# Gated context mixing, then a ternary-weight feed-forward layer with quantized activations

A Trainium2 kernel in raw Bass, and a series of changes to it. Each change is traced through the code, then its result is given.

The kernel takes 16 token tiles of 128 rows and 512 columns through a tanh-gated context step, normalizations and a SiLU-gated feed-forward layer of width 1408. Five queues run side by side: sync issues the loads and stores, gpsimd does affine, normalizing and rounding steps, and the scalar, vector and tensor engines do activations, reductions and matmuls. Each weight is divided by its mean absolute value, rounded by `round_w` into the low fp16 half of its own word, transposed in groups through two PSUM banks of `ps_tr`, and copied into `wT` as -1, 0 or 1. Activations are rounded by adding `ROUND`, which places 1536 plus the integer in the low half-word, and the copy out of PSUM removes `OFFSET`. Counting semaphores written by hand order every producer and consumer, so each engine's printed call order and each wait count decide correctness.

## The inputs

The reference program's inputs, by name, type and shape:

~~~text
x: float32 [4, 512, 512]
ctx_512: float32 [4, 512, 128]
g_xattn: float32 [1]
g_ffn: float32 [1]
L0_xattn_W: float32 [1, 256]
L0_xattn_b: float32 [1]
L0_ffn_w1: float32 [1408, 512]
L0_ffn_w2: float32 [1408, 512]
L0_ffn_w3: float32 [512, 1408]
~~~

## The kernel

This version passes the check below.

~~~python
from contextlib import ExitStack
import concourse.bass as bass
from concourse import mybir
ALU = mybir.AluOpType
ACT = mybir.ActivationFunctionType
F32 = mybir.dt.float32
F16 = mybir.dt.float16
AX_X = mybir.AxisListType.X
P = 128
BANK = 512
LN_EPS = 1e-5
RMS_EPS = 1e-6
QUANT_EPS = 1e-5
QMAX = 127.0
OFFSET = 1536.0
ROUND = float(2 ** 23 + 0x406600)
TINY = float(2.0 ** -24)
HUGE = float(2.0 ** 24)
PRE = 3
XQ = 6
AHEAD = 3
FIRST = 6
def flamingo_gated_ffn(nc, x, ctx_in, g_xattn, g_ffn, W, b, w1, w2, w3, out):
    B, N, D = x.shape
    DC = ctx_in.shape[2]
    H = w1.shape[0]
    T = B * N // P
    TB = N // P
    KD = D // P
    KH = H // P
    CHUNKS = [(c, min(c + BANK, H)) for c in range(0, H, BANK)]
    NC = len(CHUNKS)
    WCOUNT = float(H * D)
    x_t = x.rearrange("b (t p) d -> (b t) p d", p=P)
    out_t = out.rearrange("b (t p) d -> (b t) p d", p=P)
    ctx_t = ctx_in.rearrange("b (t p) d -> b p t d", p=P)
    w_t = [w1.rearrange("(t p) d -> p t d", p=P), w2.rearrange("(t p) d -> p t d", p=P),
           w3.rearrange("(t p) h -> p t h", p=P)]
    W_ROWS = [KH, KH, KD]
    PIECES = [[(0, 3), (3, 6), (6, 9), (9, 11)], [(0, 3), (3, 6), (6, 9), (9, 11)],
              [(0, 1), (1, 2), (2, 3), (3, 4)]]
    NP = 4
    GROUPS = [(j, min(j + 2, KH)) for j in range(0, KH, 2)]
    NG = len(GROUPS)
    W_STEPS = [NG, NG, NP]
    DVE_GROUPS = [[], [], []]
    POOL_GROUPS = [[n for n in range(W_STEPS[w]) if n not in DVE_GROUPS[w]] for w in range(3)]
    ABS_DVE = [[2, 3], [3], [2, 3]]
    ABS_ACT = [[k for k in range(NP) if k not in ABS_DVE[w]] for w in range(3)]
    OUT_DVE = [[], [], []]
    OUT_ACT = [[n for n in range(NG) if n not in OUT_DVE[w]] for w in range(3)]
    def done_before(pieces, w):
        return sum(len(p) for p in pieces[:w])
    HALVES = [(0, 8), (8, KH)]
    es = ExitStack()
    with es:
        def sb(name, shape, dt=F32):
            return es.enter_context(nc.sbuf_tensor(name, shape, dt))
        def sem(name):
            return es.enter_context(nc.semaphore(name))
        ident16 = sb("ident16", [P, P], F16)
        ident32 = sb("ident32", [P, P])
        ones = sb("ones", [P, P])
        minus_half = sb("minus_half", [P, 2])
        w_cols = sb("w_cols", [P, 2])
        wj_wide = sb("wj_wide", [P, P])
        b_col = sb("b_col", [P, 1])
        g_cols = sb("g_cols", [P, 2])
        t_cols = sb("t_cols", [P, 2])
        t03 = sb("t03", [P, 1])
        t04 = sb("t04", [P, 2])
        sj_wide = sb("sj_wide", [P, B, N])
        si_half = sb("si_half", [P, T])
        x_ring = sb("x_ring", [P, 4, D])
        th_ring = sb("th_ring", [P, 2, D])
        x1_all = sb("x1_all", [P, T, D])
        xn_ring = sb("xn_ring", [P, 4, D])
        xqT = sb("xqT", [P, XQ, KD, P], F16)
        raw_room = sb("raw_room", [P, KH * D])
        raw2 = sb("raw2", [P, KH * D])
        raw3 = sb("raw3", [P, KH * D])
        h_ring = raw_room[:, 0:3 * H].rearrange("p (s h) -> p s h", s=3)
        hqT = raw_room[:, 3 * H:4 * H].bitcast(F16).rearrange("p (s k t) -> p s k t", s=2, k=KH)
        raw = [raw_room[:, :].rearrange("p (t d) -> p t d", d=D), raw2[:, :].rearrange("p (t d) -> p t d", d=D),
               raw3[:, :].rearrange("p (t h) -> p t h", h=H)]
        raw_low = [raw_room[:, :].bitcast(F16).rearrange("p (t d u) -> p t d u", d=D, u=2)[:, :, :, 0],
                   raw2[:, :].bitcast(F16).rearrange("p (t d u) -> p t d u", d=D, u=2)[:, :, :, 0],
                   raw3[:, :].bitcast(F16).rearrange("p (t h u) -> p t h u", h=H, u=2)[:, :, :, 0]]
        wT = [sb("w1T", [P, KD, H], F16), sb("w2T", [P, KD, H], F16), sb("w3T", [P, KH, D], F16)]
        g_ring = sb("g_ring", [P, 4 * H])
        gate = g_ring[:, :].rearrange("p (s h) -> p s h", s=4)
        x1_rows = x1_all[:, :, :].rearrange("p t d -> p (t d)")
        CTX_AT = T * D - T * DC - B * N
        ctx_sb = x1_rows[:, CTX_AT:CTX_AT + T * DC].rearrange("p (t d) -> p t d", d=DC)
        ctxT = x1_rows[:, CTX_AT + T * DC:T * D].rearrange("p (b n) -> p b n", b=B)
        junk = sb("junk", [P, 2, 3 * D], F16)
        junk_x = sb("junk_x", [P, 2, D], F16)
        out_ring = sb("out_ring", [P, 2, D])
        bn = sb("bn", [P, T, 6])
        ln1 = sb("ln1", [P, T, 2])
        ln1_ve = sb("ln1_ve", [P, T])
        ln1_r = sb("ln1_r", [P, T])
        ln1_nu = sb("ln1_nu", [P, T])
        ln1_mn = sb("ln1_mn", [P, T])
        slope = sb("slope", [P, T])
        icept = sb("icept", [P, T])
        x1_sum = sb("x1_sum", [P, T])
        x1_sq = sb("x1_sq", [P, T])
        x1_ve = sb("x1_ve", [P, T])
        rnorm = sb("rnorm", [P, T])
        neg_mean = sb("neg_mean", [P, T])
        x_max = sb("x_max", [P, T])
        x_step = sb("x_step", [P, T])
        x_scale = sb("x_scale", [P, T])
        deq = sb("deq", [P, T, 2])
        h_sq = sb("h_sq", [P, T])
        h_max = sb("h_max", [P, T])
        h_ms = sb("h_ms", [P, T])
        h_r = sb("h_r", [P, T])
        h_floor = sb("h_floor", [P, T])
        h_step = sb("h_step", [P, T])
        h_scale = sb("h_scale", [P, T])
        h_norm_step = sb("h_norm_step", [P, T])
        h_deq = sb("h_deq", [P, T])
        w_abs = sb("w_abs", [P, 3, NP])
        w_tot = sb("w_tot", [P, 3])
        w_step = sb("w_step", [P, 3])
        w_neg = sb("w_neg", [P, 3])
        w_scale = sb("w_scale", [P, 3])
        w3_deq = sb("w3_deq", [P, 1])
        ps = [es.enter_context(nc.psum_tensor(f"ps{i}", [P, BANK], F32)) for i in range(8)]
        ps_gate, ps_up, ps_tr, ps_x, ps_y = ps[0:2], ps[2:4], ps[4:6], ps[6], ps[7]
        ps_tr16 = [t[:, :].bitcast(F16) for t in ps_tr]
        ps_x16 = ps_x[:, :].bitcast(F16)
        w_cols_in = sem("w_cols_in")
        small_in = sem("small_in")
        ctx_ld = [sem(f"ctx_ld{i}") for i in range(B)]
        x_in = [sem(f"x_in{i}") for i in range(4)]
        w_in = [[sem(f"w_in{w}_{i}") for i in range(NP)] for w in range(3)]
        consts = sem("consts")
        gates_th = sem("gates_th")
        smalls_v = sem("smalls_v")
        smalls_p = sem("smalls_p")
        wj_ready = sem("wj_ready")
        t_ready = sem("t_ready")
        ctxT_ps = sem("ctxT_ps")
        ctxT_sb = sem("ctxT_sb")
        sj_ps = sem("sj_ps")
        sj_sb = sem("sj_sb")
        si_ps = sem("si_ps")
        si_sb = sem("si_sb")
        w_abs_act = sem("w_abs_act")
        w_abs_dve = sem("w_abs_dve")
        w_sum_ps = sem("w_sum_ps")
        w_scaled = sem("w_scaled")
        w_q_pool = sem("w_q_pool")
        w_q_dve = sem("w_q_dve")
        wT_ps = sem("wT_ps")
        wT_act = sem("wT_act")
        wT_dve = sem("wT_dve")
        stats1 = sem("stats1")
        affine_pool = sem("affine_pool")
        affine_done = sem("affine_done")
        slopes = sem("slopes")
        tanh_done = sem("tanh_done")
        x1_done = sem("x1_done")
        x1_sq_done = sem("x1_sq_done")
        xn_done = sem("xn_done")
        x_scaled = sem("x_scaled")
        xq_done = sem("xq_done")
        xT_ps = sem("xT_ps")
        xT_sb = sem("xT_sb")
        deq_done = sem("deq_done")
        gate_ps = sem("gate_ps")
        silu_done = sem("silu_done")
        up_ps = sem("up_ps")
        h_done = sem("h_done")
        h_sq_done = sem("h_sq_done")
        h_maxed = sem("h_maxed")
        h_floored = sem("h_floored")
        h_scaled = sem("h_scaled")
        hq_done = sem("hq_done")
        hq_last = sem("hq_last")
        hT_dve = sem("hT_dve")
        h_deq_done = sem("h_deq_done")
        hT_ps = sem("hT_ps")
        hT_sb = sem("hT_sb")
        y_ps = sem("y_ps")
        out_done = sem("out_done")
        out_st = [sem(f"out_st{i}") for i in range(2)]
        block = es.enter_context(nc.Block())
        def transposed_w(w, n):
            lo, hi = GROUPS[n]
            bank = ps_tr16[(w * NG + n) % 2]
            if w < 2:
                return (wT[w][:, :, lo * P:hi * P],
                        bank[:, 0:(hi - lo) * KD * P].rearrange("p (k c) -> p k c", k=KD))
            return wT[2][:, lo:hi, :], bank[:, 0:(hi - lo) * D].rearrange("p (k c) -> p k c", k=hi - lo)
        @block.sync
        def _(sp):
            def load_x(i):
                if i >= 4:
                    sp.wait_ge(x1_done, i - 3)
                sp.dma_start(x_ring[:, i % 4, :], x_t[i]).then_inc(x_in[i % 4], 16)
            def load_w(w):
                for k, (lo, hi) in enumerate(PIECES[w]):
                    sp.dma_start(raw[w][:, lo:hi, :], w_t[w][:, lo:hi, :]).then_inc(w_in[w][k], 16)
            def load_ctx(n):
                sp.dma_start(ctx_sb[:, n * TB:(n + 1) * TB, :], ctx_t[n]).then_inc(ctx_ld[n], 16)
            w_halves = W.rearrange("o (a d) -> a d o", a=2)
            sp.dma_start(w_cols[:, 0:1], w_halves[0]).then_inc(w_cols_in, 16)
            load_ctx(0)
            sp.dma_start(w_cols[:, 1:2], w_halves[1]).then_inc(w_cols_in, 16)
            sp.dma_start(g_cols[:, 0:1], g_xattn.rearrange("(o a) -> o a", o=1).broadcast_to([P, 1])).then_inc(small_in, 16)
            load_x(0)
            load_x(1)
            sp.dma_start(g_cols[:, 1:2], g_ffn.rearrange("(o a) -> o a", o=1).broadcast_to([P, 1])).then_inc(small_in, 16)
            sp.dma_start(b_col[:, :], b.rearrange("(o a) -> o a", o=1).broadcast_to([P, 1])).then_inc(small_in, 16)
            load_x(2)
            load_x(3)
            load_w(0)
            load_ctx(1)
            load_w(1)
            load_ctx(2)
            load_x(4)
            load_x(5)
            load_ctx(3)
            load_w(2)
            load_x(6)
            load_x(7)
            for t in range(T + 2):
                if t + 8 < T:
                    load_x(t + 8)
                if t >= 2:
                    sp.wait_ge(out_done, t - 1)
                    sp.dma_start(out_t[t - 2], out_ring[:, t % 2, :]).then_inc(out_st[t % 2], 16)
            for s in range(2):
                sp.wait_ge(out_st[s], 16 * (T // 2))
        @block.gpsimd
        def _(pool):
            g = nc.gpsimd
            chain = [0]
            def link(ins):
                chain[0] += 1
                ins.then_inc(smalls_p, 1)
                pool.wait_ge(smalls_p, chain[0])
            g.memset(ones[:, :], 1.0).then_inc(consts, 1)
            link(g.memset(ident32[:, :], 0.0))
            g.affine_select(out=ident32[:, :], in_=ident32[:, :], compare_op=ALU.not_equal, fill=1.0,
                            base=0, pattern=[[-1, P]], channel_multiplier=1).then_inc(consts, 1)
            link(g.memset(ident16[:, :], 0.0))
            g.affine_select(out=ident16[:, :], in_=ident16[:, :], compare_op=ALU.not_equal, fill=1.0,
                            base=0, pattern=[[-1, P]], channel_multiplier=1).then_inc(consts, 1)
            link(g.memset(minus_half[:, :], -0.5))
            def slope_x(i, n=1):
                c = slice(i, i + n)
                pool.wait_ge(stats1, i + n)
                link(g.tensor_scalar(ln1_ve[:, c], ln1[:, c, 1], LN_EPS, None, ALU.add))
                link(g.tensor_tensor(ln1_r[:, c], ln1_ve[:, c], minus_half[:, 0:n], ALU.pow))
                if i == 0:
                    pool.wait_ge(t_ready, 1)
                link(g.tensor_scalar(ln1_nu[:, c], ln1_r[:, c], t04[:, 1:2], None, ALU.mult))
                g.tensor_scalar(slope[:, c], ln1_r[:, c], t04[:, 0:1], 1.0, ALU.mult, ALU.add).then_inc(slopes, 1)
                if n == 1:
                    g.tensor_scalar(icept[:, c], ln1[:, c, 0], ln1_nu[:, c], t03[:, 0:1], ALU.mult,
                                    ALU.add).then_inc(slopes, 1)
                else:
                    link(g.tensor_tensor(ln1_mn[:, c], ln1[:, c, 0], ln1_nu[:, c], ALU.mult))
                    g.tensor_scalar(icept[:, c], ln1_mn[:, c], t03[:, 0:1], None, ALU.add).then_inc(slopes, 1)
            def affine_x(i):
                pool.wait_ge(slopes, 2 * (i // 2) + 2)
                xs = x_ring[:, i % 4, :]
                g.tensor_scalar(xs, xs, slope[:, i:i + 1], icept[:, i:i + 1], ALU.mult, ALU.add).then_inc(affine_pool, 1)
            def normalise_x1(i, n=1):
                c = slice(i, i + n)
                pool.wait_ge(x1_done, i + n)
                g.tensor_scalar(neg_mean[:, c], x1_sum[:, c], -1.0 / D, None, ALU.mult)
                pool.wait_ge(x1_sq_done, i + n)
                link(g.tensor_scalar(x1_ve[:, c], x1_sq[:, c], (1.0 + RMS_EPS) / D ** 3, RMS_EPS * LN_EPS, ALU.mult, ALU.add))
                link(g.tensor_tensor(rnorm[:, c], x1_ve[:, c], minus_half[:, 0:n], ALU.pow))
                for j in range(i, i + n):
                    if j >= 4:
                        pool.wait_ge(xT_ps, j - 3)
                    g.tensor_scalar(xn_ring[:, j % 4, :], x1_all[:, j, :], neg_mean[:, j:j + 1], rnorm[:, j:j + 1],
                                    ALU.add, ALU.mult).then_inc(xn_done, 1)
            def round_x(i):
                pool.wait_ge(x_scaled, i + 1)
                xs = xn_ring[:, i % 4, :]
                g.tensor_scalar(xs, xs, x_scale[:, i:i + 1], ROUND, ALU.mult, ALU.add).then_inc(xq_done, 1)
            def round_w(w, ns):
                for n in ns:
                    lo, hi = GROUPS[n] if w < 2 else PIECES[w][n]
                    if n in DVE_GROUPS[w]:
                        continue
                    pool.wait_ge(w_scaled, w + 1)
                    g.tensor_scalar(raw_low[w][:, lo:hi, :], raw[w][:, lo:hi, :], w_scale[:, w:w + 1], TINY,
                                    ALU.mult, ALU.mult).then_inc(w_q_pool, 1)
            def floor_h(t):
                c = slice(t, t + 1)
                pool.wait_ge(h_sq_done, t + 1)
                link(g.tensor_scalar(h_ms[:, c], h_sq[:, c], 1.0 / H, RMS_EPS, ALU.mult, ALU.add))
                link(g.tensor_tensor(h_r[:, c], h_ms[:, c], minus_half[:, 0:1], ALU.pow))
                g.tensor_scalar(h_floor[:, c], h_ms[:, c], h_r[:, c], QUANT_EPS / QMAX, ALU.mult,
                                ALU.mult).then_inc(h_floored, 1)
            def round_h(t):
                c = slice(t, t + 1)
                pool.wait_ge(h_scaled, t + 1)
                r = h_ring[:, t % 3, :]
                if t < T - 1:
                    g.tensor_scalar(r, r, h_scale[:, c], ROUND, ALU.mult, ALU.add).then_inc(hq_done, 1)
                if t == 0:
                    pool.wait_ge(w_scaled, 3)
                g.tensor_scalar(h_deq[:, c], h_step[:, c], h_r[:, c], w3_deq[:, 0:1], ALU.mult,
                                ALU.mult).then_inc(h_deq_done, 1)
            slope_x(0, 2)
            slope_x(2, 2)
            affine_x(2)
            normalise_x1(0, 2)
            round_w(0, range(0, 2))
            round_x(0)
            round_w(0, range(2, 6))
            round_x(1)
            affine_x(3)
            slope_x(4, 2)
            affine_x(4)
            round_w(1, (0,))
            affine_x(5)
            round_w(1, range(1, 3))
            normalise_x1(2, 2)
            round_w(1, (3,))
            round_x(2)
            normalise_x1(4, 2)
            round_w(1, (4,))
            round_x(3)
            slope_x(6)
            round_w(1, (5,))
            round_x(4)
            round_x(5)
            slope_x(7)
            slope_x(8)
            round_w(2, range(0, 4))
            floor_h(0)
            normalise_x1(6)
            slope_x(9)
            round_h(0)
            floor_h(1)
            round_x(6)
            normalise_x1(7)
            round_h(1)
            floor_h(2)
            round_x(7)
            normalise_x1(8)
            for t in range(3, T + 1):
                round_h(t - 1)
                if t + 5 < T:
                    round_x(t + 5)
                if t + 6 < T:
                    normalise_x1(t + 6)
                if t + 7 < T:
                    slope_x(t + 7)
                if t < T:
                    floor_h(t)
        @block.scalar
        def _(act):
            s = nc.scalar
            def sum_w(w, ks):
                for k in ks:
                    lo, hi = PIECES[w][k]
                    n = done_before(ABS_ACT, w) + ABS_ACT[w].index(k)
                    if n >= 2:
                        act.wait_ge(w_abs_act, n - 1)
                    act.wait_ge(w_in[w][k], 16)
                    v = raw[w][:, lo:hi, :]
                    j = junk[:, n % 2, 0:(hi - lo) * v.shape[2]].rearrange("p (t d) -> p t d", t=hi - lo)
                    s.activation(j, v, ACT.Abs, accum_out=w_abs[:, w, k:k + 1]).then_inc(w_abs_act, 1)
            def ctx_out(n):
                act.wait_ge(ctxT_ps, n + 1)
                s.activation(ctxT[:, n, :], ps_up[0][:, :], ACT.Copy).then_inc(ctxT_sb, 1)
            def evac_w(w, ns):
                for n in ns:
                    if n in OUT_DVE[w]:
                        continue
                    k = w * NG + n
                    act.wait_ge(wT_ps, k + 1)
                    dst, src = transposed_w(w, n)
                    s.activation(dst, src, ACT.Sign).then_inc(wT_act, 1)
            def score(i):
                if i >= 2:
                    act.wait_ge(x1_done, i - 1)
                if i % TB == 0:
                    act.wait_ge(sj_sb, i // TB + 1)
                    act.wait_ge(si_sb, i // TB + 1)
                s.activation(th_ring[:, i % 2, :], sj_wide[:, i // TB, :], ACT.Tanh, bias=si_half[:, i:i + 1],
                             scale=0.5).then_inc(tanh_done, 1)
            def affine_x(i):
                act.wait_ge(slopes, 2 * (i - FIRST // 2 + 1))
                xs = x_ring[:, i % 4, :]
                s.activation(xs, xs, ACT.Identity, bias=icept[:, i:i + 1], scale=slope[:, i:i + 1]).then_inc(affine_done, 1)
            def deviations(i):
                act.wait_ge(x1_done, i + 1)
                if i >= 2:
                    act.wait_ge(x1_sq_done, i - 1)
                s.activation(junk_x[:, i % 2, :], x1_all[:, i, :], ACT.Square, bias=x1_sum[:, i:i + 1],
                             scale=-float(D), accum_out=x1_sq[:, i:i + 1]).then_inc(x1_sq_done, 1)
            def evac_x(i):
                if i >= XQ:
                    act.wait_ge(up_ps, NC * (i - XQ + 1))
                act.wait_ge(xT_ps, i + 1)
                s.activation(xqT[:, i % XQ, :, :], ps_x16[:, 0:D].rearrange("p (k c) -> p k c", k=KD), ACT.Copy,
                             bias=-OFFSET).then_inc(xT_sb, 1)
            def silu(i, c):
                n = NC * i + c
                lo, hi = CHUNKS[c]
                if c == 0:
                    act.wait_ge(deq_done, min(i + 1, PRE) if i < PRE else i + 2)
                if i >= 4:
                    act.wait_ge(h_done, n - 4 * NC + 1)
                act.wait_ge(gate_ps, n + 1)
                s.activation(gate[:, i % 4, lo:hi], ps_gate[n % 2][:, 0:hi - lo], ACT.Silu,
                             scale=deq[:, i, 0:1]).then_inc(silu_done, 1)
            def square(t):
                act.wait_ge(h_done, NC * (t + 1))
                if t >= 2:
                    act.wait_ge(h_sq_done, t - 1)
                else:
                    act.wait_ge(w_abs_act, done_before(ABS_ACT, 3))
                s.activation(junk[:, t % 2, 0:H], h_ring[:, t % 3, :], ACT.Square,
                             accum_out=h_sq[:, t:t + 1]).then_inc(h_sq_done, 1)
            def evac_h(t):
                for m, (lo, hi) in enumerate(HALVES):
                    if t == T - 1 and m == 1:
                        continue
                    act.wait_ge(hT_ps, 2 * t + m + 1)
                    if m == 0 and t >= 2:
                        act.wait_ge(y_ps, t - 1)
                    s.activation(hqT[:, t % 2, lo:hi, :],
                                 ps_tr16[m][:, 0:(hi - lo) * P].rearrange("p (k c) -> p k c", k=hi - lo), ACT.Copy,
                                 bias=-OFFSET).then_inc(hT_sb, 1)
            act.wait_ge(consts, 1)
            s.activation(junk_x[:, 1, 0:1], ones[:, 0:1], ACT.Silu).then_inc(gates_th, 1)
            act.wait_ge(small_in, 48)
            act.wait_ge(gates_th, 1)
            s.activation(t_cols[:, :], g_cols[:, :], ACT.Tanh).then_inc(gates_th, 1)
            ctx_out(0)
            score(0)
            score(1)
            sum_w(0, (0,))
            deviations(0)
            score(2)
            deviations(1)
            sum_w(0, (1,))
            ctx_out(1)
            score(3)
            sum_w(1, range(0, 2))
            evac_w(0, range(0, 2))
            sum_w(1, (2,))
            evac_x(0)
            evac_w(0, range(2, 4))
            silu(0, 0)
            ctx_out(2)
            score(4)
            deviations(2)
            score(5)
            evac_w(0, (4,))
            deviations(3)
            silu(0, 1)
            evac_w(0, (5,))
            evac_w(1, (0,))
            evac_x(1)
            deviations(4)
            evac_w(1, (1,))
            silu(0, 2)
            silu(1, 0)
            ctx_out(3)
            deviations(5)
            sum_w(2, range(0, 2))
            silu(1, 1)
            evac_x(2)
            evac_w(1, (2,))
            silu(1, 2)
            evac_w(1, (3,))
            silu(2, 0)
            evac_x(3)
            silu(2, 1)
            affine_x(6)
            silu(2, 2)
            evac_w(1, range(4, 6))
            evac_x(4)
            silu(3, 0)
            silu(3, 1)
            score(6)
            affine_x(7)
            silu(3, 2)
            square(0)
            evac_x(5)
            silu(4, 0)
            score(7)
            silu(4, 1)
            deviations(6)
            square(1)
            evac_w(2, (0,))
            deviations(7)
            evac_w(2, range(1, 4))
            silu(4, 2)
            silu(5, 0)
            evac_w(2, range(4, 6))
            affine_x(8)
            score(8)
            silu(5, 1)
            evac_h(0)
            silu(5, 2)
            square(2)
            score(9)
            evac_x(6)
            deviations(8)
            evac_h(1)
            affine_x(9)
            silu(6, 0)
            evac_x(7)
            deviations(9)
            evac_h(2)
            silu(6, 1)
            silu(6, 2)
            square(3)
            score(10)
            for t in range(4, 13):
                if t + 6 < T:
                    affine_x(t + 6)
                if t + AHEAD < T:
                    silu(t + AHEAD, 0)
                if t + 6 < T:
                    deviations(t + 6)
                if t + AHEAD < T:
                    silu(t + AHEAD, 1)
                if t + 4 < T:
                    evac_x(t + 4)
                evac_h(t - 1)
                if t + AHEAD < T:
                    silu(t + AHEAD, 2)
                if t + 7 < T:
                    score(t + 7)
                square(t)
            square(13)
            evac_h(12)
            square(14)
            evac_h(13)
            square(15)
            evac_h(14)
            evac_h(15)
        @block.vector
        def _(dve):
            v = nc.vector
            chain = [0]
            def link(ins):
                chain[0] += 1
                ins.then_inc(smalls_v, 1)
                dve.wait_ge(smalls_v, chain[0])
            def stats_x(i):
                dve.wait_ge(x_in[i % 4], 16 * (i // 4 + 1))
                link(v.bn_stats(bn[:, i, :], x_ring[:, i % 4, :]))
                v.bn_aggr(ln1[:, i, :], bn[:, i, :]).then_inc(stats1, 1)
            def affine_x(i):
                dve.wait_ge(slopes, 2 * (i // 2) + 2)
                xs = x_ring[:, i % 4, :]
                link(v.tensor_scalar(xs, xs, slope[:, i:i + 1], icept[:, i:i + 1], ALU.mult, ALU.add))
            def make_x1(i):
                if 2 <= i < FIRST:
                    dve.wait_ge(affine_pool, i - 1)
                if i >= FIRST:
                    dve.wait_ge(affine_done, i - FIRST + 1)
                dve.wait_ge(tanh_done, i + 1)
                v.scalar_tensor_tensor(out=x1_all[:, i, :], in0=th_ring[:, i % 2, :], scalar=t03[:, 0:1],
                                       in1=x_ring[:, i % 4, :], op0=ALU.mult, op1=ALU.add,
                                       accum_out=x1_sum[:, i:i + 1]).then_inc(x1_done, 1)
            def scale_x(i):
                c = slice(i, i + 1)
                dve.wait_ge(xn_done, i + 1)
                link(v.tensor_reduce(out=x_max[:, c], in_=xn_ring[:, i % 4, :], axis=AX_X, op=ALU.max,
                                     apply_absolute_value=True))
                link(v.tensor_scalar(x_step[:, c], x_max[:, c], 1.0 / QMAX, QUANT_EPS / QMAX, ALU.mult, ALU.max))
                v.reciprocal(x_scale[:, c], x_step[:, c]).then_inc(x_scaled, 1)
            def scale_w(w):
                dve.wait_ge(w_sum_ps, w + 1)
                link(v.reduce_sum(w_tot[:, w:w + 1], ps_y[:, w * NP:(w + 1) * NP], AX_X))
                link(v.tensor_scalar(w_step[:, w:w + 1], w_tot[:, w:w + 1], 1.0 / WCOUNT, QUANT_EPS, ALU.mult, ALU.max))
                if w == 2:
                    v.tensor_scalar(w3_deq[:, 0:1], w_step[:, 2:3], t_cols[:, 1:2], None, ALU.mult)
                v.reciprocal(w_scale[:, w:w + 1], w_step[:, w:w + 1])
                v.tensor_scalar(w_neg[:, w:w + 1], w_step[:, w:w + 1], -1.0, None, ALU.mult).then_inc(w_scaled, 1)
                dve.wait_ge(w_scaled, w + 1)
            def sum_w(w, ks):
                for k in ks:
                    lo, hi = PIECES[w][k]
                    dve.wait_ge(w_in[w][k], 16)
                    rows = raw[w][:, lo:hi, :].rearrange("p t d -> p (t d)")
                    v.tensor_reduce(out=w_abs[:, w, k:k + 1], in_=rows, axis=AX_X, op=ALU.add,
                                    apply_absolute_value=True).then_inc(w_abs_dve, 1)
            def scores_out(n):
                dve.wait_ge(sj_ps, n + 1)
                v.tensor_copy(sj_wide[:, n, :], ps_up[1][:, :]).then_inc(sj_sb, 1)
                if n == 0:
                    dve.wait_ge(small_in, 48)
                dve.wait_ge(si_ps, n + 1)
                v.tensor_scalar(si_half[:, n * TB:(n + 1) * TB], ps_y[:, 64 + n * TB:64 + (n + 1) * TB], b_col[:, 0:1],
                                0.5, ALU.add, ALU.mult).then_inc(si_sb, 1)
            def evac_w(w, ns):
                for n in ns:
                    if n in OUT_ACT[w]:
                        continue
                    dve.wait_ge(wT_ps, w * NG + n + 1)
                    dst, src = transposed_w(w, n)
                    v.tensor_scalar(dst, src, -OFFSET, None, ALU.add).then_inc(wT_dve, 1)
            def dequant(i, lo, hi):
                dve.wait_ge(x_scaled, i + 1)
                v.tensor_scalar(deq[:, i, lo:hi], w_step[:, lo:hi], x_step[:, i:i + 1], None, ALU.mult).then_inc(deq_done, 1)
            def dequant_up_first():
                dve.wait_ge(x_scaled, PRE)
                v.tensor_scalar(deq[:, 0:PRE, 1], x_step[:, 0:PRE], w_step[:, 1:2], None, ALU.mult).then_inc(deq_done, 1)
            def hidden(t, c):
                n = NC * t + c
                lo, hi = CHUNKS[c]
                if c == 0 and t >= 3:
                    dve.wait_ge(hT_ps, 2 * (t - 2))
                if c == 0:
                    dve.wait_ge(deq_done, max(t + 2, PRE + 1))
                dve.wait_ge(silu_done, n + 1)
                dve.wait_ge(up_ps, n + 1)
                v.scalar_tensor_tensor(out=h_ring[:, t % 3, lo:hi], in0=ps_up[n % 2][:, 0:hi - lo],
                                       scalar=deq[:, t, 1:2], in1=gate[:, t % 4, lo:hi], op0=ALU.mult,
                                       op1=ALU.mult).then_inc(h_done, 1)
            def max_h(t):
                c = slice(t, t + 1)
                dve.wait_ge(h_done, NC * (t + 1))
                v.tensor_reduce(out=h_max[:, c], in_=h_ring[:, t % 3, :], axis=AX_X, op=ALU.max,
                                apply_absolute_value=True).then_inc(h_maxed, 1)
            def scale_h(t):
                c = slice(t, t + 1)
                dve.wait_ge(h_maxed, t + 1)
                dve.wait_ge(h_floored, t + 1)
                link(v.tensor_scalar(h_step[:, c], h_max[:, c], 1.0 / QMAX, h_floor[:, c], ALU.mult, ALU.max))
                v.reciprocal(h_scale[:, c], h_step[:, c]).then_inc(h_scaled, 1)
            def round_last():
                t = T - 1
                dve.wait_ge(h_scaled, t + 1)
                for lo, hi in HALVES:
                    r = h_ring[:, t % 3, lo * P:hi * P]
                    v.tensor_scalar(r, r, h_scale[:, t:t + 1], ROUND, ALU.mult, ALU.add).then_inc(hq_last, 1)
            def evac_last():
                lo, hi = HALVES[1]
                dve.wait_ge(hT_ps, 2 * T)
                v.tensor_scalar(hqT[:, (T - 1) % 2, lo:hi, :],
                                ps_tr16[1][:, 0:(hi - lo) * P].rearrange("p (k c) -> p k c", k=hi - lo), -OFFSET,
                                None, ALU.add).then_inc(hT_dve, 1)
            def finish(t):
                if t >= 2:
                    dve.wait_ge(out_st[t % 2], 16 * (t // 2))
                dve.wait_ge(h_deq_done, t + 1)
                dve.wait_ge(y_ps, t + 1)
                v.scalar_tensor_tensor(out=out_ring[:, t % 2, :], in0=ps_y[:, :], scalar=h_deq[:, t:t + 1],
                                       in1=x1_all[:, t, :], op0=ALU.mult, op1=ALU.add).then_inc(out_done, 1)
            dve.wait_ge(consts, 1)
            dve.wait_ge(w_cols_in, 32)
            v.tensor_scalar(wj_wide[:, :], ones[:, :], w_cols[:, 1:2], None, ALU.mult).then_inc(wj_ready, 1)
            dve.wait_ge(gates_th, 2)
            v.tensor_scalar(t03[:, :], t_cols[:, 0:1], 0.3, None, ALU.mult)
            v.tensor_scalar(t04[:, 0:1], t_cols[:, 0:1], 0.4, None, ALU.mult)
            v.tensor_scalar(t04[:, 1:2], t_cols[:, 0:1], -0.4, None, ALU.mult).then_inc(t_ready, 1)
            dve.wait_ge(t_ready, 1)
            stats_x(0)
            stats_x(1)
            stats_x(2)
            scores_out(0)
            affine_x(0)
            affine_x(1)
            make_x1(0)
            stats_x(3)
            make_x1(1)
            sum_w(0, range(2, 4))
            scale_w(0)
            scale_x(0)
            scores_out(1)
            scale_x(1)
            dequant(0, 0, 1)
            sum_w(1, (3,))
            stats_x(4)
            stats_x(5)
            make_x1(2)
            dequant(1, 0, 1)
            scale_w(1)
            make_x1(3)
            scores_out(2)
            make_x1(4)
            make_x1(5)
            sum_w(2, (2,))
            scale_x(2)
            stats_x(6)
            sum_w(2, (3,))
            dequant(2, 0, 1)
            dequant_up_first()
            scale_x(3)
            scale_x(4)
            stats_x(7)
            scale_x(5)
            scores_out(3)
            stats_x(8)
            stats_x(9)
            hidden(0, 0)
            dequant(3, 0, 2)
            hidden(0, 1)
            dequant(4, 0, 2)
            dequant(5, 0, 2)
            scale_w(2)
            hidden(0, 2)
            hidden(1, 0)
            hidden(1, 1)
            make_x1(6)
            hidden(1, 2)
            make_x1(7)
            hidden(2, 0)
            max_h(0)
            scale_h(0)
            hidden(2, 1)
            hidden(2, 2)
            scale_x(6)
            max_h(1)
            hidden(3, 0)
            scale_h(1)
            scale_x(7)
            make_x1(8)
            max_h(2)
            dequant(6, 0, 2)
            finish(0)
            scale_h(2)
            stats_x(10)
            make_x1(9)
            scale_x(8)
            hidden(3, 1)
            hidden(3, 2)
            finish(1)
            max_h(3)
            scale_x(9)
            dequant(7, 0, 2)
            finish(2)
            dequant(8, 0, 2)
            scale_h(3)
            make_x1(10)
            dequant(9, 0, 2)
            hidden(4, 0)
            stats_x(11)
            hidden(4, 1)
            hidden(4, 2)
            max_h(4)
            scale_x(10)
            for t in range(5, 13):
                finish(t - 2)
                scale_h(t - 1)
                if t + 6 < T:
                    make_x1(t + 6)
                if t + 5 < T:
                    dequant(t + 5, 0, 2)
                hidden(t, 0)
                if t + 7 < T:
                    stats_x(t + 7)
                hidden(t, 1)
                hidden(t, 2)
                max_h(t)
                if t + 6 < T:
                    scale_x(t + 6)
            finish(11)
            scale_h(12)
            hidden(13, 0)
            hidden(13, 1)
            hidden(13, 2)
            hidden(14, 0)
            hidden(14, 1)
            max_h(13)
            scale_h(13)
            hidden(14, 2)
            max_h(14)
            hidden(15, 0)
            finish(12)
            scale_h(14)
            hidden(15, 1)
            hidden(15, 2)
            finish(13)
            max_h(15)
            scale_h(15)
            round_last()
            finish(14)
            evac_last()
            finish(15)
        @block.tensor
        def _(pe):
            m = nc.tensor
            def transpose_ctx(n):
                pe.wait_ge(ctx_ld[n], 16)
                if n >= 1:
                    pe.wait_ge(ctxT_sb, n)
                for k in range(TB):
                    last = m.transpose(ps_up[0][:, k * P:(k + 1) * P], ctx_sb[:, n * TB + k, :], ident32[:, :])
                last.then_inc(ctxT_ps, 1)
            def cross_scores(n, sums):
                pe.wait_ge(ctxT_sb, n + 1)
                if n >= 1:
                    pe.wait_ge(sj_sb, n)
                m.matmul(ps_up[1][:, :], wj_wide[:, :], ctxT[:, n, :], start=True, stop=True).then_inc(sj_ps, 1)
                if n >= 1:
                    pe.wait_ge(si_sb, n)
                if sums:
                    pe.wait_ge(w_scaled, sums)
                for i in range(n * TB, (n + 1) * TB):
                    last = m.matmul(ps_y[:, 64 + i:65 + i], ctxT[:, n, (i % TB) * P:(i % TB + 1) * P],
                                    w_cols[:, 0:1], start=True, stop=True)
                last.then_inc(si_ps, 1)
            def sum_w(w, scores):
                pe.wait_ge(w_abs_act, done_before(ABS_ACT, w + 1))
                pe.wait_ge(w_abs_dve, done_before(ABS_DVE, w + 1))
                pe.wait_ge(si_sb, scores)
                if w >= 1:
                    pe.wait_ge(w_scaled, w)
                m.matmul(ps_y[:, w * NP:(w + 1) * NP], ones[:, :], w_abs[:, w, :], start=True,
                         stop=True).then_inc(w_sum_ps, 1)
            def w_left(w, n):
                by_act = done_before(OUT_ACT, w) + len([g for g in OUT_ACT[w] if g <= n])
                by_dve = done_before(OUT_DVE, w) + len([g for g in OUT_DVE[w] if g <= n])
                pe.wait_ge(wT_act, by_act)
                if by_dve:
                    pe.wait_ge(wT_dve, by_dve)
            def transpose_w(w, ns):
                for n in ns:
                    lo, hi = GROUPS[n]
                    k = w * NG + n
                    if k >= 2:
                        w_left((k - 2) // NG, (k - 2) % NG)
                    if w == 2:
                        pe.wait_ge(w_q_pool, done_before(POOL_GROUPS, 3))
                        if DVE_GROUPS[2]:
                            pe.wait_ge(w_q_dve, done_before(DVE_GROUPS, 3))
                    elif n in DVE_GROUPS[w]:
                        pe.wait_ge(w_q_dve, done_before(DVE_GROUPS, w) + DVE_GROUPS[w].index(n) + 1)
                    else:
                        pe.wait_ge(w_q_pool, done_before(POOL_GROUPS, w) + POOL_GROUPS[w].index(n) + 1)
                    at = 0
                    if w < 2:
                        blocks = [(t, d) for d in range(KD) for t in range(lo, hi)]
                    else:
                        blocks = [(t, j) for j in range(lo, hi) for t in range(KD)]
                    for t, d in blocks:
                        last = m.transpose(ps_tr16[k % 2][:, at:at + P], raw_low[w][:, t, d * P:(d + 1) * P], ident16[:, :])
                        at += P
                    last.then_inc(wT_ps, 1)
            xn_low = xn_ring[:, :, :].bitcast(F16).rearrange("p s (d u) -> p s d u", u=2)[:, :, :, 0]
            h_low = raw_room[:, 0:3 * H].bitcast(F16).rearrange("p (s h u) -> p s h u", s=3, u=2)[:, :, :, 0]
            def transpose_x(i):
                if i >= 1:
                    pe.wait_ge(xT_sb, i)
                pe.wait_ge(xq_done, i + 1)
                for k in range(KD):
                    last = m.transpose(ps_x16[:, k * P:(k + 1) * P], xn_low[:, i % 4, k * P:(k + 1) * P], ident16[:, :])
                last.then_inc(xT_ps, 1)
            def product(i, c, w, bank, free, done):
                n = NC * i + c
                lo, hi = CHUNKS[c]
                if n >= 2:
                    pe.wait_ge(free, n - 1)
                if i == 0:
                    w_left(w, min(2 * c + 1, NG - 1))
                for k in range(KD):
                    last = m.matmul(bank[n % 2][:, 0:hi - lo], xqT[:, i % XQ, k, :], wT[w][:, k, lo:hi],
                                    start=(k == 0), stop=(k == KD - 1))
                last.then_inc(done, 1)
            def gate_product(i, c):
                if c == 0:
                    pe.wait_ge(xT_sb, i + 1)
                product(i, c, 0, ps_gate, silu_done, gate_ps)
            def up_product(i, c):
                if i == 0 and c == 0:
                    pe.wait_ge(ctxT_sb, B)
                if i == 0 and c == 1:
                    pe.wait_ge(sj_sb, B)
                product(i, c, 1, ps_up, h_done, up_ps)
            def transpose_h(t):
                if t == 0:
                    w_left(2, NG - 1)
                if t < T - 1:
                    pe.wait_ge(hq_done, t + 1)
                for n, (lo, hi) in enumerate(HALVES):
                    if t == T - 1:
                        pe.wait_ge(hq_last, n + 1)
                    if t >= 1:
                        pe.wait_ge(hT_sb, 2 * t - 1 + n)
                    for k in range(lo, hi):
                        last = m.transpose(ps_tr16[n][:, (k - lo) * P:(k - lo + 1) * P],
                                           h_low[:, t % 3, k * P:(k + 1) * P], ident16[:, :])
                    last.then_inc(hT_ps, 1)
            def last_product(t):
                if t >= 1:
                    pe.wait_ge(out_done, t)
                for k in range(KH):
                    if k in (0, 8):
                        if t == T - 1 and k == 8:
                            pe.wait_ge(hT_dve, 1)
                        else:
                            pe.wait_ge(hT_sb, 2 * t + 1 + k // 8)
                    last = m.matmul(ps_y[:, :], hqT[:, t % 2, k, :], wT[2][:, k, :], start=(k == 0), stop=(k == KH - 1))
                last.then_inc(y_ps, 1)
            pe.wait_ge(consts, 3)
            pe.wait_ge(wj_ready, 1)
            transpose_ctx(0)
            cross_scores(0, 0)
            sum_w(0, 1)
            transpose_ctx(1)
            cross_scores(1, 1)
            transpose_w(0, range(0, 4))
            transpose_x(0)
            gate_product(0, 0)
            sum_w(1, 2)
            transpose_ctx(2)
            transpose_w(0, (4,))
            cross_scores(2, 2)
            gate_product(0, 1)
            transpose_w(0, (5,))
            transpose_w(1, (0,))
            transpose_x(1)
            transpose_ctx(3)
            gate_product(0, 2)
            transpose_w(1, (1,))
            gate_product(1, 0)
            gate_product(1, 1)
            transpose_w(1, range(2, 4))
            transpose_x(2)
            gate_product(1, 2)
            cross_scores(3, 2)
            up_product(0, 0)
            gate_product(2, 0)
            transpose_x(3)
            gate_product(2, 1)
            gate_product(2, 2)
            up_product(0, 1)
            transpose_w(1, range(4, 6))
            transpose_x(4)
            sum_w(2, 4)
            gate_product(3, 0)
            gate_product(3, 1)
            transpose_x(5)
            up_product(0, 2)
            gate_product(3, 2)
            gate_product(4, 0)
            up_product(1, 0)
            up_product(1, 1)
            gate_product(4, 1)
            up_product(1, 2)
            up_product(2, 0)
            gate_product(4, 2)
            transpose_w(2, range(0, 2))
            up_product(2, 1)
            up_product(2, 2)
            transpose_w(2, (2,))
            gate_product(5, 0)
            transpose_w(2, range(3, 5))
            up_product(3, 0)
            transpose_w(2, (5,))
            gate_product(5, 1)
            transpose_h(0)
            gate_product(5, 2)
            up_product(3, 1)
            transpose_x(6)
            last_product(0)
            up_product(3, 2)
            transpose_h(1)
            gate_product(6, 0)
            transpose_x(7)
            last_product(1)
            transpose_h(2)
            gate_product(6, 1)
            gate_product(6, 2)
            transpose_x(8)
            last_product(2)
            for t in range(4, 13):
                for c in range(NC - 1):
                    if t + AHEAD < T:
                        gate_product(t + AHEAD, c)
                    up_product(t, c)
                transpose_h(t - 1)
                up_product(t, NC - 1)
                if t + AHEAD < T:
                    gate_product(t + AHEAD, NC - 1)
                if t + 5 < T:
                    transpose_x(t + 5)
                last_product(t - 1)
            for c in range(NC):
                up_product(13, c)
            up_product(14, 0)
            up_product(14, 1)
            transpose_h(12)
            up_product(14, 2)
            up_product(15, 0)
            last_product(12)
            transpose_h(13)
            up_product(15, 1)
            up_product(15, 2)
            last_product(13)
            transpose_h(14)
            last_product(14)
            transpose_h(15)
            last_product(15)
_INS = ['x', 'ctx_512', 'g_xattn', 'g_ffn', 'L0_xattn_W', 'L0_xattn_b', 'L0_ffn_w1', 'L0_ffn_w2', 'L0_ffn_w3']
_OUTS = [((4, 512, 512), 'float32')]
def kernel(**inputs):
    import numpy as _np
    import concourse.bacc as _bacc
    from concourse import mybir as _mybir
    from concourse.bass_utils import run_bass_kernel_spmd as _run
    nc = _bacc.Bacc("TRN2", target_bir_lowering=False, num_devices=1)
    arrays, args = {}, []
    for name in _INS:
        a = _np.ascontiguousarray(inputs[name])
        arrays[f"in_{name}_dram"] = a
        args.append(nc.dram_tensor(f"in_{name}_dram", a.shape, _mybir.dt.from_np(a.dtype), kind="ExternalInput").ap())
    for i, (shape, dtype) in enumerate(_OUTS):
        dt = _mybir.dt.from_np(_np.dtype(dtype))
        args.append(nc.dram_tensor(f"out_{i}_dram", shape, dt, kind="ExternalOutput").ap())
    flamingo_gated_ffn(nc, *args)
    r = _run(nc, [arrays], core_ids=[0])
    return r.results[0]["out_0_dram"]
~~~

## The check

Each version is built for the chip and then run in the instruction-level simulator with its race detector on. The run must end, and the outputs must be finite and agree with the reference within bounds. A version can fail by a data race (a PSUM bank conflict among them), a semaphore race, a deadlock, NaN or inf, wrong values, a read of memory that it has not written, or a refusal by the build. The simulator fills memory that was never written with NaN and refuses most reads of bytes that still belong to an earlier tile.

## Change 1, to the kernel above

~~~diff
--- before.py
+++ after.py
@@ -383,7 +383,7 @@
                     k = w * NG + n
                     act.wait_ge(wT_ps, k + 1)
                     dst, src = transposed_w(w, n)
-                    s.activation(dst, src, ACT.Sign).then_inc(wT_act, 1)
+                    s.activation(dst, src, ACT.Copy, bias=-OFFSET).then_inc(wT_act, 1)
             def score(i):
                 if i >= 2:
                     act.wait_ge(x1_done, i - 1)
~~~

In the scalar engine's `evac_w`, the change replaces the `ACT.Sign` activation with `ACT.Copy` and a bias of `-OFFSET`. Two things are to be checked: whether every value written to `wT` stays within -1, 0 and 1 for weights larger than `w_step`, and whether the half-words that `round_w` writes through `raw_low` carry the offset that the copy removes.

`round_w` multiplies each weight by `w_scale` and by `TINY`, 2^-24, the smallest step of fp16. The half-word therefore holds the rounded ratio of weight to `w_step`, counted in steps of 2^-24, and no line clips it: a weight of 2.4 times `w_step` gives 2 steps. Taking the sign was what folded every such count to -1, 0 or 1, and `ACT.Copy` does no folding.

Both operations in `round_w` are `ALU.mult`. The addend `ROUND`, which puts 1536 into the half-word in `round_x` and `round_h`, does not occur there. The source in PSUM is thus within a few 2^-24 of zero, and adding `-OFFSET` gives -1536, since fp16 steps by 1 at that size. Every entry of all three `wT` becomes -1536.

The increments of `wT_act` are unchanged, so the run ends. For a token whose quantized inputs sum below zero, all 1408 hidden values are equal and positive and round to 127. `last_product` sums 1408 products of 127 and -1536, and after `h_deq` each output column carries about -2.16 million times `w3_deq`.

Verdict: it gives wrong values.

Result: the version gave wrong values.

~~~text
output 0 (4, 512, 512): relative error 2.971e+04 (under 2e-2 is asked for); farthest at (3, 62, 377): 32518.75390625 for -1.320452094078064
~~~

## Change 2, to the kernel above

~~~diff
--- before.py
+++ after.py
@@ -14,8 +14,6 @@
 QMAX = 127.0
 OFFSET = 1536.0
 ROUND = float(2 ** 23 + 0x406600)
-TINY = float(2.0 ** -24)
-HUGE = float(2.0 ** 24)
 PRE = 3
 XQ = 6
 AHEAD = 3
@@ -47,7 +45,7 @@
     POOL_GROUPS = [[n for n in range(W_STEPS[w]) if n not in DVE_GROUPS[w]] for w in range(3)]
     ABS_DVE = [[2, 3], [3], [2, 3]]
     ABS_ACT = [[k for k in range(NP) if k not in ABS_DVE[w]] for w in range(3)]
-    OUT_DVE = [[], [], []]
+    OUT_DVE = [[], [], [n for n in range(NG) if n % 2 == 1]]
     OUT_ACT = [[n for n in range(NG) if n not in OUT_DVE[w]] for w in range(3)]
     def done_before(pieces, w):
         return sum(len(p) for p in pieces[:w])
@@ -153,6 +151,7 @@
         w_abs_dve = sem("w_abs_dve")
         w_sum_ps = sem("w_sum_ps")
         w_scaled = sem("w_scaled")
+        w_clip = sem("w_clip")
         w_q_pool = sem("w_q_pool")
         w_q_dve = sem("w_q_dve")
         wT_ps = sem("wT_ps")
@@ -292,9 +291,9 @@
                     lo, hi = GROUPS[n] if w < 2 else PIECES[w][n]
                     if n in DVE_GROUPS[w]:
                         continue
-                    pool.wait_ge(w_scaled, w + 1)
-                    g.tensor_scalar(raw_low[w][:, lo:hi, :], raw[w][:, lo:hi, :], w_scale[:, w:w + 1], TINY,
-                                    ALU.mult, ALU.mult).then_inc(w_q_pool, 1)
+                    pool.wait_ge(w_clip, w * NG + n + 1)
+                    r = raw[w][:, lo:hi, :]
+                    g.tensor_scalar(r, r, w_scale[:, w:w + 1], ROUND, ALU.mult, ALU.add).then_inc(w_q_pool, 1)
             def floor_h(t):
                 c = slice(t, t + 1)
                 pool.wait_ge(h_sq_done, t + 1)
@@ -383,7 +382,7 @@
                     k = w * NG + n
                     act.wait_ge(wT_ps, k + 1)
                     dst, src = transposed_w(w, n)
-                    s.activation(dst, src, ACT.Sign).then_inc(wT_act, 1)
+                    s.activation(dst, src, ACT.Copy, bias=-OFFSET).then_inc(wT_act, 1)
             def score(i):
                 if i >= 2:
                     act.wait_ge(x1_done, i - 1)
@@ -500,10 +499,10 @@
             square(1)
             evac_w(2, (0,))
             deviations(7)
-            evac_w(2, range(1, 4))
+            evac_w(2, (2,))
             silu(4, 2)
             silu(5, 0)
-            evac_w(2, range(4, 6))
+            evac_w(2, (4,))
             affine_x(8)
             score(8)
             silu(5, 1)
@@ -588,6 +587,14 @@
                 v.reciprocal(w_scale[:, w:w + 1], w_step[:, w:w + 1])
                 v.tensor_scalar(w_neg[:, w:w + 1], w_step[:, w:w + 1], -1.0, None, ALU.mult).then_inc(w_scaled, 1)
                 dve.wait_ge(w_scaled, w + 1)
+            def clip_w(w, ns):
+                for n in ns:
+                    lo, hi = GROUPS[n] if w < 2 else PIECES[w][n]
+                    r = raw[w][:, lo:hi, :]
+                    v.tensor_scalar(r, r, w_step[:, w:w + 1], w_neg[:, w:w + 1], ALU.min, ALU.max).then_inc(w_clip, 1)
+                    if n in DVE_GROUPS[w]:
+                        dve.wait_ge(w_clip, w * NG + n + 1)
+                        v.tensor_scalar(r, r, w_scale[:, w:w + 1], ROUND, ALU.mult, ALU.add).then_inc(w_q_dve, 1)
             def sum_w(w, ks):
                 for k in ks:
                     lo, hi = PIECES[w][k]
@@ -677,8 +684,10 @@
             make_x1(1)
             sum_w(0, range(2, 4))
             scale_w(0)
+            clip_w(0, range(0, 3))
             scale_x(0)
             scores_out(1)
+            clip_w(0, range(3, 6))
             scale_x(1)
             dequant(0, 0, 1)
             sum_w(1, (3,))
@@ -688,10 +697,14 @@
             dequant(1, 0, 1)
             scale_w(1)
             make_x1(3)
+            clip_w(1, range(0, 2))
             scores_out(2)
             make_x1(4)
+            clip_w(1, range(2, 4))
             make_x1(5)
+            clip_w(1, (4,))
             sum_w(2, (2,))
+            clip_w(1, (5,))
             scale_x(2)
             stats_x(6)
             sum_w(2, (3,))
@@ -710,7 +723,9 @@
             dequant(4, 0, 2)
             dequant(5, 0, 2)
             scale_w(2)
+            clip_w(2, range(0, 2))
             hidden(0, 2)
+            clip_w(2, range(2, 4))
             hidden(1, 0)
             hidden(1, 1)
             make_x1(6)
@@ -718,10 +733,13 @@
             make_x1(7)
             hidden(2, 0)
             max_h(0)
+            evac_w(2, (1,))
             scale_h(0)
             hidden(2, 1)
             hidden(2, 2)
+            evac_w(2, (3,))
             scale_x(6)
+            evac_w(2, (5,))
             max_h(1)
             hidden(3, 0)
             scale_h(1)
~~~

The change quantizes weights by a vector-engine `clip_w` and an in-place `ROUND` on gpsimd, evacuates by subtracting `OFFSET`, and gives the third weight's odd groups to the vector engine. Two things are to be checked: whether `w_clip` reaches each count `round_w` awaits only once that piece is clipped, and whether the vector engine's `evac_w(2, ...)` calls wait on no transpose that depends on its later work.

`clip_w` raises `w_clip` once per step, and the vector block calls it for weights 0, 1 and 2 in ascending order: counts 1 to 6, 7 to 12 and 13 to 16. `round_w` waits for `w * NG + n + 1` with `NG` 6, the same numbers. The Trainium skill's page "PSUM — Partial Sum Buffer" says the vector queue is strict FIFO and that an increment attached to an engine instruction fires on its completion, so each count means that piece is clipped. Values within `w_step` become 1535 to 1537 after `ROUND`, and removing `OFFSET` leaves -1, 0 or 1.

`evac_w(2, (1,))` awaits `wT_ps` 14. That transpose needs `w_q_pool` 16, hence both `clip_w(2, ...)` calls, and `h_done` 5 through `up_product(2, 0)`; all stand earlier in the vector order. `evac_w(2, (3,))` awaits 16, which needs `wT_dve` 1 and `h_done` 7 from `hidden(2, 0)`. `evac_w(2, (5,))` awaits 18, which needs `wT_dve` 2, `wT_act` 14 from scalar groups 0 and 2, and `h_done` 8 from `hidden(2, 1)`. No wait depends on later vector work.

Verdict: it passes the check.

Result: the version passed the check.

## Change 3, on top of change 2

~~~diff
--- before.py
+++ after.py
@@ -45,7 +45,7 @@
     POOL_GROUPS = [[n for n in range(W_STEPS[w]) if n not in DVE_GROUPS[w]] for w in range(3)]
     ABS_DVE = [[2, 3], [3], [2, 3]]
     ABS_ACT = [[k for k in range(NP) if k not in ABS_DVE[w]] for w in range(3)]
-    OUT_DVE = [[], [], [n for n in range(NG) if n % 2 == 1]]
+    OUT_DVE = [[], [], []]
     OUT_ACT = [[n for n in range(NG) if n not in OUT_DVE[w]] for w in range(3)]
     def done_before(pieces, w):
         return sum(len(p) for p in pieces[:w])
~~~

The change empties `OUT_DVE[2]`, so that `OUT_ACT[2]` lists all groups of the third weight, and leaves every `evac_w` call where it stands. Two things are to be checked: whether each bank of `ps_tr` is copied into `wT[2]` before its next transpose, and whether the scalar block's `evac_w(2, ...)` calls cover every listed group so that `wT_act` reaches the counts in `w_left`.

Group n of the third weight is transposed into bank `(12 + n) % 2` of `ps_tr`, and before it, for n of 2 and above, `w_left(2, n - 2)` awaits `wT_act` at 12 + (n - 1). That is a count, not a group. The vector calls for groups 1, 3 and 5 now hit `if n in OUT_ACT[w]:` and issue nothing. The scalar engine copies group 0 (count 13) and group 2 (count 14). Group 3 needs 14, which group 2 supplies, so its transpose overwrites bank 1 although group 1 was never copied into `wT[2]`.

The scalar block's calls are `evac_w(2, (0,))`, `evac_w(2, (2,))` and `evac_w(2, (4,))`: three groups of the six in `OUT_ACT[2]`. After group 3 the tensor engine has posted `wT_ps` 16. For group 4 it calls `w_left(2, 2)`, which awaits `wT_act` 15 while the count is 14. The next scalar increment is in `evac_w(2, (4,))`, which first awaits `wT_ps` 17, and only group 4's transpose posts that.

Each engine waits for the other. The missing rows of `wT[2]` are a second fault, but `last_product(0)`, their first reader, stands later in the tensor order.

Verdict: it deadlocks.

Result: the version deadlocked.

~~~text
DeadlockException: Deadlock detected!
simulate(): machine quiescent with 16 timeline(s) still parked — deadlock:
  Core 0: PE waits for ACT, ACT waits for PE.
  Core 0: PE is stuck at I-2162 (EventSemaphore, just before kernel.py:867): wT_act (Sem142) is 14 and must b
~~~
